# A change to a kernel

A Trainium2 kernel in Tile for eight cores. Each change is traced through the code before it is run; then its result is given, and at the end why.

## The inputs

From the reference program:

~~~python
kernel_name = 'mk_decoder_postln_d1_seqx_r8_f606eb'
~~~

The reference program's inputs, by name, type and shape, before any split over the cores:

~~~text
x: bfloat16 [1, 1024, 128]
ctx_1024: bfloat16 [1, 6404, 128]
L0_attn_qkv_w: bfloat16 [128, 384]
L0_attn_qkv_b: bfloat16 [384]
L0_attn_proj_w: bfloat16 [128, 128]
L0_attn_proj_b: bfloat16 [128]
L0_ffn_gate_w: bfloat16 [8, 128]
L0_ffn_w13_weight: bfloat16 [8, 512, 128]
L0_ffn_w2_weight: bfloat16 [8, 128, 256]
~~~

## The kernel

This version passes the check below.

~~~python
from contextlib import ExitStack
import concourse.bass as bass
from concourse import mybir
from concourse.masks import make_identity
F32 = mybir.dt.float32
F32R = mybir.dt.float32r
F16 = mybir.dt.float16
BF16 = mybir.dt.bfloat16
AF = mybir.ActivationFunctionType
ALU = mybir.AluOpType
AX = mybir.AxisListType
ET = mybir.EngineType
PSUM = bass.MemoryType.PSUM
N = 1024
F = 6404
FM = 6400
NCH = 51
E = 8
SCALE = 8.0 ** -0.5
BETA = 0.89
def input_shard_spec():
    return {}
def kernel(tc, ins, outs):
    nc = tc.nc
    x, ctx = ins["x"], ins["ctx_1024"]
    out = outs[0]
    with (
        tc.tile_pool(name="const", bufs=1) as cp,
        tc.tile_pool(name="work", bufs=1) as wp,
        tc.tile_pool(name="pp", bufs=3) as pp,
        tc.tile_pool(name="gp", bufs=5) as gp,
        tc.tile_pool(name="po", bufs=2, space=PSUM) as po,
        tc.tile_pool(name="pm", bufs=2, space=PSUM) as pm,
        tc.manual_schedule(engines={ET.PE, ET.Activation, ET.DVE, ET.Pool}),
        ExitStack() as es,
    ):
        ps_cm = tc.tile_pool(name="ps", bufs=2, space=PSUM)
        ps = ps_cm.__enter__()
        def mtile(shape, dt=F32, name="m"):
            return pm.tile(shape, dt, name=name, tag="m")
        pid = nc.vector.partition_id()
        xT = cp.tile([128, 1, N], BF16, name="xT")
        nc.sync.dma_start_transpose(out=xT[:], in_=x[0])
        wqkv = cp.tile([128, 384], BF16, name="wqkv")
        nc.scalar.dma_start(out=wqkv[:], in_=ins["L0_attn_qkv_w"][:, :])
        bq = cp.tile([1, 384], BF16, name="bq")
        nc.scalar.dma_start(out=bq[:], in_=ins["L0_attn_qkv_b"][:].unsqueeze(0))
        wpj = cp.tile([128, 128], BF16, name="wpj")
        bp = cp.tile([1, 128], BF16, name="bp")
        bvc = cp.tile([128, 1], BF16, name="bvc")
        gw = cp.tile([128, 8], BF16, name="gw")
        ctxT = cp.tile([128, 1, NCH * 128], BF16, name="ctxT")
        ctxb = cp.tile([128, NCH, 128], BF16, name="ctxb")
        w13T = cp.tile([128, 1, E * 512], BF16, name="w13T")
        w2T = cp.tile([128, 2, E * 128], BF16, name="w2T")
        nc.sync.dma_start_transpose(out=ctxT[:, :, 0:FM], in_=ctx[0, 0:FM])
        nc.sync.dma_start(out=wpj[:], in_=ins["L0_attn_proj_w"][:, :])
        nc.sync.dma_start(out=bp[:], in_=ins["L0_attn_proj_b"][:].unsqueeze(0))
        nc.sync.dma_start(out=bvc[:], in_=ins["L0_attn_qkv_b"][256:384].unsqueeze(1))
        for k in range(5):
            nc.sync.dma_start(
                out=ctxb[:, 10 * k:10 * k + 10, :],
                in_=ctx[0, 1280 * k:1280 * (k + 1)].rearrange("(c p) h -> p c h", p=128),
            )
        idf = cp.tile([128, 128], F32, name="idf")
        make_identity(nc, idf[:])
        tiny = cp.tile([1, 2], F32, name="tiny")
        nc.vector.memset(tiny[:], 0.0)
        warm = cp.tile([128, 256], BF16, name="warm")
        nc.vector.memset(warm[:], 0.0)
        v3 = wp.tile([128, 8, 16, 32], BF16, name="v3")
        nc.gpsimd.memset(v3[:, :, :, 16:32], 1.0)
        nc.scalar.activation(tiny[:, 0:1], tiny[:, 1:2], AF.Exp)
        wt = ps.tile([128, 2, 512], F32, name="wt", tag="s")
        for k in range(13):
            nc.tensor.matmul(wt[:, 0, 0:256], lhsT=warm[:, 0:128], rhs=warm[:, 0:256], start=True, stop=True)
        dirs = cp.tile([128, 2, 8], F32, name="dirs")
        dtmp = [dirs[:, 0], cp.tile([128, 8], F32, name="dt0")[:], cp.tile([128, 8], F32, name="dt1")[:], dirs[:, 1]]
        nc.vector.tensor_reduce(out=dirs[:, 0], in_=idf[:].rearrange("p (g d) -> p d g", d=8), axis=AX.X, op=ALU.add)
        g16 = cp.tile([128, 16], F32, name="g16")
        nc.vector.tensor_reduce(out=g16[:], in_=idf[:].rearrange("p (g d) -> p g d", d=8), axis=AX.X, op=ALU.add)
        for b in range(3):
            a = dtmp[b].rearrange("p (x s y) -> p x s y", s=2, y=1 << b)
            r = dtmp[b + 1].rearrange("p (x s y) -> p x s y", s=2, y=1 << b)
            nc.gpsimd.tensor_add(r[:, :, 0], a[:, :, 0], a[:, :, 1])
            nc.gpsimd.tensor_sub(r[:, :, 1], a[:, :, 0], a[:, :, 1])
        nc.gpsimd.tensor_scalar(dirs[:, 1], dirs[:, 1], 8.0 ** -0.5, None, ALU.mult)
        hb = cp.tile([128, 2, 4, 16], F32, name="hb")
        g4 = g16[:].rearrange("p (t l i) -> p t l i", t=2, l=2)
        dflat = dirs[:].rearrange("p s m -> p (s m)")
        for t in range(2):
            nc.gpsimd.tensor_mul(hb[:, t], dflat.unsqueeze(1).to_broadcast([128, 4, 16]),
                                 g4[:, t, 0, :].unsqueeze(2).to_broadcast([128, 4, 16]))
        lmk = cp.tile([128, 1], F32, name="lmk")
        nc.vector.tensor_reduce(out=lmk[:], in_=g4[:, :, 1, :], axis=AX.XY, op=ALU.add)
        m4 = cp.tile([128, 4], F32, name="m4")
        nc.vector.tensor_reduce(out=m4[:], in_=g4.rearrange("p t l i -> p i t l"), axis=AX.XY, op=ALU.add)
        nml = cp.tile([128, 1], F32, name="nml")
        nc.vector.tensor_scalar_mul(nml[:], lmk[:], -1.0)
        m0 = cp.tile([128, 1], F32, name="m0")
        nc.vector.tensor_scalar(m0[:], lmk[:], -1.0, 1.0, ALU.mult, ALU.add)
        g8 = cp.tile([128, 8], F32, name="g8")
        nc.vector.tensor_reduce(out=g8[:], in_=idf[:].rearrange("p (g m) -> p g m", m=16), axis=AX.X, op=ALU.add)
        bc = cp.tile([128, 2, 2, 4, 8], BF16, name="bc")
        nc.vector.memset(bc[:], 0.0)
        nc.vector.tensor_scalar_mul(bc[:, :, 1, :, 0], g8[:].rearrange("p (t i) -> p t i", t=2), -BETA / 128.0)
        m4f = cp.tile([128, 4, 128], BF16, name="m4f")
        nc.vector.tensor_copy(m4f[:], m4[:].unsqueeze(2).to_broadcast([128, 4, 128]))
        ones = cp.tile([1, 128], BF16, name="ones")
        nc.vector.memset(ones[:], 1.0)
        wq0 = cp.tile([128, 4, 2, 32], BF16, name="wq0")
        nc.vector.memset(wq0[:, :, 1, :], 0.0)
        bq0 = cp.tile([1, 4, 2, 32], BF16, name="bq0")
        nc.vector.memset(bq0[:], 0.0)
        ni0 = cp.tile([128, 128], BF16, name="ni0")
        nc.vector.tensor_scalar(ni0[:], idf[:], m0[:], -1.0, ALU.mult, ALU.mult)
        wk2 = cp.tile([128, 4, 2, 32], BF16, name="wk2")
        wq2 = cp.tile([128, 4, 2, 32], BF16, name="wq2")
        bq2 = cp.tile([1, 4, 2, 32], BF16, name="bq2")
        wq_v = wqkv[:, 0:128].rearrange("p (a c) -> p a c", a=4)
        wk_v = wqkv[:, 128:256].rearrange("p (a c) -> p a c", a=4)
        bq_v = bq[:, 0:128].rearrange("p (a c) -> p a c", a=4)
        for l in range(2):
            nc.vector.tensor_copy(wk2[:, :, l, :], wk_v)
            nc.vector.tensor_copy(wq2[:, :, l, :], wq_v)
            nc.scalar.copy(bq2[:, :, l, :], bq_v)
        nc.scalar.copy(bq0[:, :, 0, :], bq_v)
        def fl(t):
            return t[:].rearrange("p (u t) l c -> p u (t l c)", u=2)
        wk2f, wq2f, wq0f, bq2f, bq0f = fl(wk2), fl(wq2), fl(wq0), fl(bq2), fl(bq0)
        xo = cp.tile([128, 128], BF16, name="xo")
        nc.vector.tensor_copy(xo[:], xT[:, 0, :].rearrange("p (t r) -> p t r", r=8)[:, :, bass.ds(pid, 1)].rearrange("p t r -> p (t r)"))
        nc.vector.tensor_copy(wq0[:, :, 0, :], wq_v)
        onef = cp.tile([128, 128], F32, name="onef")
        mhalf = cp.tile([128, 1], F32, name="mhalf")
        idb = cp.tile([128, 128], BF16, name="idb")
        def late_constants():
            nc.gpsimd.memset(ctxb[:, 50, :], 0.0)
            nc.gpsimd.memset(ctxT[:, 0, FM:], 0.0)
            nc.gpsimd.memset(mhalf[:], -0.5)
            nc.gpsimd.memset(onef[:], 1.0)
            nc.gpsimd.tensor_copy(idb[:], idf[:])
            nc.sync.dma_start(out=ctxb[0:4, 50, :], in_=ctx[0, FM:F])
            with nc.allow_non_contiguous_dma(reason="four columns"):
                nc.sync.dma_start(out=ctxT[:, 0, FM:F], in_=ctx[0, FM:F].rearrange("a b -> b a"))
                nc.sync.dma_start(out=gw[:], in_=ins["L0_ffn_gate_w"][:, :].rearrange("e h -> h e"))
            nc.sync.dma_start_transpose(out=w13T[:], in_=ins["L0_ffn_w13_weight"].rearrange("e i h -> (e i) h"))
            nc.sync.dma_start_transpose(out=w2T[:], in_=ins["L0_ffn_w2_weight"].rearrange("e h i -> (e h) i"))
        kk = wp.tile([128, 2, N], BF16, name="kk")
        kk2 = wp.tile([128, 2, N], BF16, name="kk2")
        qq1 = wp.tile([128, 2, 4, 128], BF16, name="qq1")
        qq2 = wp.tile([128, 2, 4, 128], BF16, name="qq2")
        qh = [wp.tile([128, 128], BF16, name=f"qh{u}") for u in range(2)]
        aq = [wp.tile([128, 128], BF16, name=f"aq{u}") for u in range(2)]
        qz = [wp.tile([128, 128], BF16, name=f"qz{u}") for u in range(2)]
        wc = [wp.tile([128, 128], BF16, name=f"wc{u}") for u in range(2)]
        ma = [wp.tile([128, 1], F32, name=f"ma{u}") for u in range(2)]
        bcf = bc[:].rearrange("p t l i d -> p (t l i d)")
        hbf = hb[:].rearrange("p t i m -> p (t i m)")
        def kproj_mm(u, lo, hi):
            kp = mtile([128, hi - lo], name="kp")
            nc.tensor.matmul(kp[:], lhsT=wk2f[:, u, :], rhs=xT[:, 0, lo:hi], start=True, stop=True)
            return kp
        def khigh(kp, n, eng):
            kh = pp.tile([128, 512], BF16, name="kh")
            if eng is nc.scalar:
                nc.scalar.copy(kh[:, 0:n], kp[:])
            else:
                nc.vector.tensor_copy(kh[:, 0:n], kp[:])
            return kh
        def ksplit(u, lo, hi, kp, kh):
            n = hi - lo
            nc.vector.scalar_tensor_tensor(
                out=kk[:, u, lo:hi], in0=kh[:, 0:n], scalar=nml[:], in1=kp[:], op0=ALU.mult, op1=ALU.add)
            nc.gpsimd.tensor_scalar(kk2[:, u, lo:hi], kh[:, 0:n], m0[:], lmk[:], ALU.mult, ALU.add)
        def kproj(u, lo, hi):
            kp = kproj_mm(u, lo, hi)
            ksplit(u, lo, hi, kp, khigh(kp, hi - lo, nc.vector))
        def kscale(u, kp):
            nc.vector.tensor_reduce(out=ma[u][:], in_=kp[:], axis=AX.X, op=ALU.add, apply_absolute_value=True)
            nc.vector.tensor_scalar(wc[u][:], hbf, ma[u][:], None, ALU.mult)
        def vproj(b):
            vp = mtile([128, 4, 128], name="vp")
            for k in range(4):
                c = 4 * b + k
                nc.tensor.matmul(vp[:, k, :], lhsT=xT[:, 0, 128 * c:128 * (c + 1)], rhs=wqkv[:, 256:384], start=True, stop=True)
            vv = vp[:].rearrange("p c (h d) -> p c h d", d=8)
            sl = slice(4 * b, 4 * b + 4)
            nc.vector.tensor_copy(v3[:, sl, :, 0:8], vv)
            nc.vector.tensor_sub(v3[:, sl, :, 8:16], vv, v3[:, sl, :, 0:8])
        def qproj(u, pool):
            pq = pool.tile([128, 128], F32, name="pq", tag="o" if pool is po else "m")
            nc.tensor.matmul(pq[:], lhsT=wq2f[:, u, :], rhs=xo[:], start=True, stop=False)
            nc.tensor.matmul(pq[:], lhsT=bq2f[:, u, :], rhs=ones[:], start=False, stop=True)
            return pq
        def qsize(u, pool):
            hq = pool.tile([128, 128], F32, name="hq", tag="o" if pool is po else "m")
            nc.tensor.matmul(hq[:], lhsT=wc[u][:], rhs=qh[u][:], start=True, stop=True)
            nc.scalar.activation(aq[u][:], hq[:], AF.Abs)
        def zmat(u, pool):
            z = pool.tile([128, 128], F32, name="z", tag="o" if pool is po else "m")
            nc.tensor.matmul(z[:], lhsT=wq0f[:, u, :], rhs=xo[:], start=True, stop=False)
            nc.tensor.matmul(z[:], lhsT=bq0f[:, u, :], rhs=ones[:], start=False, stop=False)
            nc.tensor.matmul(z[:], lhsT=ni0[:], rhs=qh[u][:], start=False, stop=False)
            nc.tensor.matmul(z[:], lhsT=bcf, rhs=aq[u][:], start=False, stop=True)
            return z
        def expand(dst, src, u):
            nc.vector.tensor_mul(dst[:, u], src[u][:].unsqueeze(1).to_broadcast([128, 4, 128]), m4f[:])
        def S_half(s, u, c, w):
            a, b = ((kk, qq1), (kk2, qq2))[w]
            for t in range(2):
                nc.tensor.matmul(
                    s[:, t, :], lhsT=a[64 * t:64 * t + 64, u, 128 * c:128 * c + 128],
                    rhs=b[64 * t:64 * t + 64, u].rearrange("p i q -> p (i q)"),
                    start=(w == 0), stop=(w == 1))
        def S(u, c):
            s = ps.tile([128, 2, 512], F32, name="s", tag="s")
            S_half(s, u, c, 0)
            S_half(s, u, c, 1)
            return s
        def EXP(s):
            p = pp.tile([128, 2, 512], F16, name="p")
            nc.scalar.activation(p[:], s[:], AF.Exp, scale=SCALE)
            return p
        ops = [None, None]
        def PV(u, c, p):
            if c == 0:
                ops[u] = po.tile([128, 2, 128], F32, name="op", tag="o")
            for t in range(2):
                for i in range(4):
                    nc.tensor.matmul(
                        ops[u][32 * i:32 * i + 32, t, :], lhsT=v3[:, c, 8 * u + 4 * t + i, :],
                        rhs=p[:, t, 128 * i:128 * i + 128],
                        start=(c == 0 and t == 0), stop=(c == 7 and t == 1), skip_group_check=True)
        o = wp.tile([128, 128], F32, name="o")
        def epilogue(u):
            raw = [pp.tile([128, 128], F32, name=f"raw{t}") for t in range(2)]
            tp = mtile([128, 8, 32], name="tp")
            for t in range(2):
                nc.vector.tensor_copy(raw[t][:], ops[u][:, t])
                nc.tensor.transpose(tp[:, 4 * t:4 * t + 4, :], raw[t][:], idf[:])
            if u == 1:
                warm_up(2)
            rd = wp.tile([128, 8], F32, name=f"rd{u}")
            nc.vector.reciprocal(rd[:], tp[:, :, 16])
            t1 = pp.tile([128, 8, 8], F32, name="t1")
            nc.vector.tensor_reduce(out=t1[:], in_=tp[:, :, 0:16].rearrange("p h (s d) -> p h d s", s=2), axis=AX.X, op=ALU.add)
            nc.vector.tensor_mul(o[:, 64 * u:64 * u + 64].rearrange("p (h d) -> p h d", d=8), t1[:],
                                 rd[:].unsqueeze(2).to_broadcast([128, 8, 8]))
        spool = [ps, 1024]
        def warm_up(n):
            wt = spool[0].tile([128, spool[1]], F32, name="wt", tag="s")
            for k in range(n):
                nc.tensor.matmul(wt[:, 0:256], lhsT=warm[:, 0:128], rhs=warm[:, 0:256], start=True, stop=True)
        kp0 = kproj_mm(0, 0, 128)
        pq0 = qproj(0, po)
        kscale(0, kp0)
        kh0 = khigh(kp0, 128, nc.scalar)
        nc.scalar.copy(qh[0][:], pq0[:])
        ksplit(0, 0, 128, kp0, kh0)
        late_constants()
        qsize(0, pm)
        z0 = zmat(0, po)
        expand(qq1, qh, 0)
        nc.scalar.copy(qz[0][:], z0[:])
        kp0 = kproj_mm(0, 128, 512)
        kh0 = khigh(kp0, 384, nc.scalar)
        s_of, p_of = {}, {}
        s_of[0] = ps.tile([128, 2, 512], F32, name="s", tag="s")
        S_half(s_of[0], 0, 0, 0)
        expand(qq2, qz, 0)
        S_half(s_of[0], 0, 0, 1)
        ksplit(0, 128, 512, kp0, kh0)
        vproj(0)
        s_of[1] = S(0, 1)
        def q1():
            pq1 = qproj(1, pm)
            nc.scalar.copy(qh[1][:], pq1[:])
        def k1a():
            kp = kproj_mm(1, 0, 128)
            kh = khigh(kp, 128, nc.vector)
            kscale(1, kp)
            ksplit(1, 0, 128, kp, kh)
        def k1b():
            qsize(1, pm)
        def k1c():
            z1 = zmat(1, pm)
            nc.vector.tensor_copy(qz[1][:], z1[:])
        cs = wp.tile([128, 8], F32, name="cs")
        cjk = wp.tile([128, 1408], BF16, name="cjk")
        def cmax(k):
            nc.vector.tensor_reduce(out=cs[:, k:k + 1], in_=ctxb[:, 10 * k:10 * k + 10, :].rearrange("p c h -> p (c h)"),
                                    axis=AX.X, op=ALU.max, apply_absolute_value=True)
        def csquare():
            nc.scalar.activation(cjk[:], ctxb[:, 40:NCH, :].rearrange("p c h -> p (c h)"), AF.Square, accum_out=cs[:, 4:5])
        def cbound():
            c4 = wp.tile([128, 4], F32, name="c4")
            nc.vector.tensor_mul(c4[:], cs[:, 0:4], cs[:, 0:4])
            nc.vector.tensor_reduce(out=cs[:, 5:6], in_=c4[:], axis=AX.X, op=ALU.max)
            nc.vector.scalar_tensor_tensor(out=cs[:, 6:7], in0=cs[:, 5:6], scalar=128.0, in1=cs[:, 4:5], op0=ALU.mult, op1=ALU.add)
        units = [(u, c) for u in range(2) for c in range(8)]
        side = {
            0: lambda: kproj(0, 512, 1024),
            1: lambda: q1(),
            2: lambda: vproj(1),
            3: lambda: k1a(),
            4: lambda: (k1b(), expand(qq1, qh, 1)),
            5: lambda: (k1c(), kproj(1, 128, 512)),
            6: lambda: (expand(qq2, qz, 1), kproj(1, 512, 1024)),
            8: lambda: cmax(0),
            9: lambda: epilogue(0),
            10: lambda: cmax(1),
            11: lambda: cmax(2),
            12: lambda: cmax(3),
        }
        for n in range(16):
            p_of[n] = EXP(s_of[n])
            if n + 1 >= 2 and n + 1 < 16:
                s_of[n + 1] = S(*units[n + 1])
            if n >= 1:
                PV(*units[n - 1], p_of[n - 1])
            if n in side:
                side[n]()
        bvb = wp.tile([128, 128], BF16, name="bvb")
        nc.gpsimd.tensor_copy(bvb[:], bvc[:].to_broadcast([128, 128]))
        gwf = wp.tile([128, 8], F32, name="gwf")
        nc.gpsimd.tensor_copy(gwf[:], gw[:])
        PV(*units[15], p_of[15])
        csquare()
        warm_up(2)
        epilogue(1)
        y = po.tile([128, 128], F32, name="y", tag="o")
        nc.tensor.matmul(y[:], lhsT=xo[:], rhs=idb[:], start=True, stop=False)
        nc.tensor.matmul(y[:], lhsT=bvb[:], rhs=wpj[:], start=False, stop=False)
        nc.tensor.matmul(y[:], lhsT=ones[:], rhs=bp[:], start=False, stop=False)
        warm_up(3)
        nc.scalar.activation(tiny[:, 0:1], tiny[:, 1:2], AF.Gelu_apprx_tanh)
        oT = mtile([128, 128], name="oT")
        nc.tensor.transpose(oT[:], o[:], idf[:])
        warm_up(3)
        oh = wp.tile([128, 128], BF16, name="oh")
        ol = wp.tile([128, 128], BF16, name="ol")
        cbound()
        nc.scalar.copy(oh[:], oT[:])
        nc.vector.tensor_sub(ol[:], oT[:], oh[:])
        nc.tensor.matmul(y[:], lhsT=oh[:], rhs=wpj[:], start=False, stop=False)
        nc.tensor.matmul(y[:], lhsT=ol[:], rhs=wpj[:], start=False, stop=True)
        ca = mtile([128, 1], name="ca")
        nc.tensor.matmul(ca[:], lhsT=onef[:], rhs=cs[:, 6:7], start=True, stop=True)
        warm_up(11)
        ps_cm.__exit__(None, None, None)
        px = es.enter_context(tc.tile_pool(name="px", bufs=4, space=PSUM))
        spool[:] = [px, 512]
        def layernorm(src, dst, between=None):
            st = pp.tile([128, 6], F32, name="st")
            nc.vector.bn_stats(st[:], src)
            mv = pp.tile([128, 2], F32, name="mv")
            nc.vector.bn_aggr(mv[:], st[:])
            ve = pp.tile([128, 1], F32, name="ve")
            nc.vector.tensor_scalar_add(ve[:], mv[:, 1:2], 1e-5)
            rs = pp.tile([128, 1], F32, name="rs")
            nc.gpsimd.tensor_tensor(rs[:], ve[:], mhalf[:], ALU.pow)
            xc = pp.tile([128, 128], F32, name="xc")
            nc.vector.tensor_scalar_sub(xc[:], src, mv[:, 0:1])
            if between is not None:
                between()
            nc.vector.tensor_scalar_mul(dst, xc[:], rs[:])
        al = wp.tile([128, 1], F32, name="al")
        ia = wp.tile([128, 1], F32, name="ia")
        def hscale():
            ci = wp.tile([128, 1], F32, name="ci")
            nc.vector.tensor_scalar_max(ci[:], ca[:], 1e-30)
            nc.vector.reciprocal(ci[:], ci[:])
            nc.vector.tensor_scalar(al[:], ci[:], 450.0, 1.0, ALU.mult, ALU.min)
            nc.vector.reciprocal(ia[:], al[:])
        x1 = wp.tile([128, 128], F32, name="x1")
        layernorm(y[:], x1[:])
        x1T = mtile([128, 128], name="x1T")
        nc.tensor.transpose(x1T[:], x1[:], idf[:])
        xh = wp.tile([128, 128], BF16, name="xh")
        xl = wp.tile([128, 128], BF16, name="xl")
        warm_up(2)
        nc.scalar.copy(xh[:], x1T[:])
        nc.vector.tensor_sub(xl[:], x1T[:], xh[:])
        hscale()
        acc = po.tile([128, 128], F32, name="acc", tag="o")
        nu = (NCH + 3) // 4
        def S2(k):
            n = min(4, NCH - 4 * k)
            s = px.tile([128, 4, 128], F32, name="s2", tag="s")
            order = ([(w, j) for w in range(2) for j in range(n)] if k == 0
                     else [(w, j) for j in range(n) for w in range(2)])
            for w, j in order:
                c = 4 * k + j
                nc.tensor.matmul(s[:, j, :], lhsT=ctxT[:, 0, 128 * c:128 * c + 128], rhs=(xh, xl)[w][:],
                                 start=(w == 0 and (j == 0 or k > 0)), stop=(w == 1), skip_group_check=(k == 0))
            return s
        def GH(k, s):
            n = min(4, NCH - 4 * k)
            g = gp.tile([128, 4, 128], F32, name="g")
            nc.scalar.activation(g[:, 0:n], s[:, 0:n], AF.Gelu_apprx_tanh)
            h = gp.tile([128, 4, 128], F16, name="h")
            nc.vector.scalar_tensor_tensor(out=h[:, 0:n], in0=s[:, 0:n], scalar=al[:], in1=g[:, 0:n],
                                           op0=ALU.mult, op1=ALU.mult)
            return h
        def AV(k, h):
            n = min(4, NCH - 4 * k)
            for j in range(n):
                c = 4 * k + j
                nc.tensor.matmul(acc[:], lhsT=h[:, j, :], rhs=ctxb[:, c, :], start=(c == 0), stop=(c == NCH - 1))
        hk = {}
        for k in range(nu + 3):
            if k < nu:
                hk[k] = GH(k, S2(k))
            if k >= 3:
                AV(k - 3, hk[k - 3])
        nc.scalar.activation(tiny[:, 0:1], tiny[:, 1:2], AF.Silu)
        y2 = wp.tile([128, 128], F32, name="y2")
        warm_up(14)
        nc.vector.scalar_tensor_tensor(out=y2[:], in0=acc[:], scalar=ia[:], in1=x1[:], op0=ALU.mult, op1=ALU.add)
        x2 = wp.tile([128, 128], F32, name="x2")
        layernorm(y2[:], x2[:])
        ev = wp.tile([128, 8, 128], BF16, name="ev")
        with tc.collective(replica_groups=[list(range(8))], shared_outs=[ev[:]], sems=1) as cc:
            (recv,) = cc.sems
            x2T = mtile([128, 128], name="x2T")
            nc.tensor.transpose(x2T[:], x2[:], idf[:])
            warm_up(2)
            x2b = wp.tile([128, 128], BF16, name="x2b")
            x2f = wp.tile([128, 128], F32, name="x2f")
            nc.scalar.copy(x2b[:], x2T[:])
            nc.vector.tensor_copy(x2f[:], x2T[:])
            gus, sis, acs, oes, tes = {}, {}, {}, {}, {}
            def GU(e):
                gus[e] = px.tile([128, 4, 128], F32, name="gu", tag="s")
                for j in range(4):
                    col = e * 512 + 128 * j
                    nc.tensor.matmul(gus[e][:, j, :], lhsT=w13T[:, 0, col:col + 128], rhs=x2b[:], start=True, stop=True)
            def SILU(e):
                sis[e] = gp.tile([128, 2, 128], F32, name="si")
                nc.scalar.activation(sis[e][:], gus[e][:, 0:2, :], AF.Silu)
            def MUL(e):
                acs[e] = gp.tile([128, 2, 128], BF16, name="ac")
                nc.vector.tensor_mul(acs[e][:], gus[e][:, 2:4, :], sis[e][:])
            def OE(e):
                if e % 2 == 0:
                    oe = po.tile([128, 2, 128], F32, name="oe", tag="o")
                    oes[e], oes[e + 1] = oe[:, 0], oe[:, 1]
                for j in range(2):
                    nc.tensor.matmul(oes[e], lhsT=acs[e][:, j, :], rhs=w2T[:, j, 128 * e:128 * e + 128],
                                     start=(j == 0), stop=(j == 1))
            def SCL(e):
                tes[e] = gp.tile([128, 128], BF16, name="te")
                nc.scalar.activation(tes[e][:], oes[e], AF.Copy, scale=cw[:, e:e + 1])
            def SUM(e):
                nc.tensor.matmul(ym[:], lhsT=idb[:], rhs=tes[e][:], start=(e == 0), stop=(e == 5))
            GU(0)
            lg = mtile([128, 8], name="lg")
            nc.tensor.matmul(lg[:], lhsT=x2f[:], rhs=gwf[:], start=True, stop=True)
            GU(1)
            GU(2)
            GU(3)
            ym = mtile([128, 128], name="ym")
            for e in range(4):
                SILU(e)
            lg3 = lg[:].rearrange("p (g e) -> p g e", e=2)
            lp = wp.tile([128, 4, 2], F32, name="lp")
            nc.vector.tensor_copy(lp[:], lg3)
            gm8 = wp.tile([128, 4, 2], F32, name="gm8")
            nc.vector.tensor_max(gm8[:], lp[:, :, 0:1].to_broadcast([128, 4, 2]), lp[:, :, 1:2].to_broadcast([128, 4, 2]))
            gt = wp.tile([128, 8], F32, name="gt")
            nc.vector.max(gt[:], gm8[:].rearrange("p g e -> p (g e)"))
            mk = wp.tile([128, 8], F32, name="mk")
            nc.vector.tensor_scalar(mk[:], gm8[:].rearrange("p g e -> p (g e)"), gt[:, 2:3], -1e30, ALU.is_lt, ALU.mult)
            lm = wp.tile([128, 8], F32, name="lm")
            nc.vector.tensor_add(lm[:], lp[:].rearrange("p g e -> p (g e)"), mk[:])
            MUL(0)
            t8 = wp.tile([128, 8], F32, name="t8")
            nc.vector.max(t8[:], lm[:])
            MUL(1)
            df = wp.tile([128, 1], F32, name="df")
            nc.vector.tensor_sub(df[:], t8[:, 0:1], t8[:, 1:2])
            th = wp.tile([128, 1], F32, name="th")
            nc.scalar.activation(th[:], df[:], AF.Tanh, scale=0.5)
            MUL(2)
            c2 = wp.tile([128, 8], F32, name="c2")
            nc.vector.tensor_scalar(c2[:], lm[:], t8[:, 1:2], None, ALU.is_ge)
            MUL(3)
            w2s = wp.tile([128, 1], F32, name="w2s")
            nc.vector.tensor_scalar(w2s[:], th[:], -0.5, 0.5, ALU.mult, ALU.add)
            c1 = wp.tile([128, 8], F32, name="c1")
            nc.vector.tensor_scalar(c1[:], lm[:], t8[:, 0:1], th[:], ALU.is_ge, ALU.mult)
            cw = wp.tile([128, 8], F32, name="cw")
            nc.vector.scalar_tensor_tensor(out=cw[:], in0=c2[:], scalar=w2s[:], in1=c1[:], op0=ALU.mult, op1=ALU.add)
            for e in range(4):
                GU(e + 4)
                OE(e)
                SILU(e + 4)
                MUL(e + 4)
            for e in range(4):
                SCL(e)
            SUM(0)
            SUM(1)
            OE(4)
            OE(5)
            SUM(2)
            SUM(3)
            OE(6)
            OE(7)
            for e in range(4, 6):
                SCL(e)
                SUM(e)
            ya = wp.tile([128, 128], F32, name="ya")
            nc.vector.tensor_add(ya[:], ym[:], x2[:])
            yb = wp.tile([128, 128], F32, name="yb")
            nc.vector.scalar_tensor_tensor(out=yb[:], in0=oes[6], scalar=cw[:, 6:7], in1=ya[:], op0=ALU.mult, op1=ALU.add)
            y3 = wp.tile([128, 128], F32, name="y3")
            nc.vector.scalar_tensor_tensor(out=y3[:], in0=oes[7], scalar=cw[:, 7:8], in1=yb[:], op0=ALU.mult, op1=ALU.add)
            x3 = wp.tile([128, 128], BF16, name="x3")
            layernorm(y3[:], x3[:])
            cc.remote_dma_broadcast_einops(ev[:], x3[:], remote_sem=recv, repeat="R p f -> S p R f")
            cc.wait_inc(recv, 16, acquire=[ev[:]])
        nc.sync.dma_start(out=out[0].rearrange("(p r) f -> p r f", r=8), in_=ev[:])
~~~

## The check

Each version is built for the chip and then run in the instruction-level simulator with its race detector on. The run must end, and the outputs must be finite and agree with the reference within bounds. A version can fail by a data race, a semaphore race, a deadlock, NaN or inf, wrong values, a read of memory that it has not written, or a refusal by the build. The simulator fills memory that was never written with NaN and refuses most reads of bytes that still belong to an earlier tile. Tile gives a tile its slot at its first write; tiles of one tag take their slots in the order in which the code first writes them, while other ready work may be reordered; a deadlock over slots is found when the kernel is built.

## Change 1, to the kernel above

~~~diff
--- before.py
+++ after.py
@@ -18,6 +18,8 @@
 E = 8
 SCALE = 8.0 ** -0.5
 BETA = 0.89
+DEN_LO = 1e-3
+DEN_HI = 1e8
 def input_shard_spec():
     return {}
 def kernel(tc, ins, outs):
@@ -233,6 +235,7 @@
                         rhs=p[:, t, 128 * i:128 * i + 128],
                         start=(c == 0 and t == 0), stop=(c == 7 and t == 1), skip_group_check=True)
         o = wp.tile([128, 128], F32, name="o")
+        safe = wp.tile([128, 16], F32, name="safe")
         def epilogue(u):
             raw = [pp.tile([128, 128], F32, name=f"raw{t}") for t in range(2)]
             tp = mtile([128, 8, 32], name="tp")
@@ -243,10 +246,15 @@
                 warm_up(2)
             rd = wp.tile([128, 8], F32, name=f"rd{u}")
             nc.vector.reciprocal(rd[:], tp[:, :, 16])
+            dn = wp.tile([128, 8], F32, name=f"dn{u}")
+            nc.vector.tensor_copy(dn[:], tp[:, :, 16])
             t1 = pp.tile([128, 8, 8], F32, name="t1")
             nc.vector.tensor_reduce(out=t1[:], in_=tp[:, :, 0:16].rearrange("p h (s d) -> p h d s", s=2), axis=AX.X, op=ALU.add)
             nc.vector.tensor_mul(o[:, 64 * u:64 * u + 64].rearrange("p (h d) -> p h d", d=8), t1[:],
                                  rd[:].unsqueeze(2).to_broadcast([128, 8, 8]))
+            dc = wp.tile([128, 8], F32, name=f"dc{u}")
+            nc.vector.tensor_scalar(dc[:], dn[:], DEN_LO, DEN_HI, ALU.max, ALU.min)
+            nc.vector.tensor_tensor(safe[:, 8 * u:8 * u + 8], dc[:], dn[:], ALU.is_equal)
         spool = [ps, 1024]
         def warm_up(n):
             wt = spool[0].tile([128, spool[1]], F32, name="wt", tag="s")
@@ -347,6 +355,8 @@
         nc.tensor.matmul(y[:], lhsT=ol[:], rhs=wpj[:], start=False, stop=True)
         ca = mtile([128, 1], name="ca")
         nc.tensor.matmul(ca[:], lhsT=onef[:], rhs=cs[:, 6:7], start=True, stop=True)
+        nsafe = mtile([1, 16], name="nsafe")
+        nc.tensor.matmul(nsafe[:], lhsT=onef[:, 0:1], rhs=safe[:], start=True, stop=True)
         warm_up(11)
         ps_cm.__exit__(None, None, None)
         px = es.enter_context(tc.tile_pool(name="px", bufs=4, space=PSUM))
@@ -361,9 +371,9 @@
             rs = pp.tile([128, 1], F32, name="rs")
             nc.gpsimd.tensor_tensor(rs[:], ve[:], mhalf[:], ALU.pow)
             xc = pp.tile([128, 128], F32, name="xc")
-            nc.vector.tensor_scalar_sub(xc[:], src, mv[:, 0:1])
             if between is not None:
                 between()
+            nc.vector.tensor_scalar_sub(xc[:], src, mv[:, 0:1])
             nc.vector.tensor_scalar_mul(dst, xc[:], rs[:])
         al = wp.tile([128, 1], F32, name="al")
         ia = wp.tile([128, 1], F32, name="ia")
@@ -374,7 +384,54 @@
             nc.vector.tensor_scalar(al[:], ci[:], 450.0, 1.0, ALU.mult, ALU.min)
             nc.vector.reciprocal(ia[:], al[:])
         x1 = wp.tile([128, 128], F32, name="x1")
-        layernorm(y[:], x1[:])
+        nsum = wp.tile([1, 1], F32, name="nsum")
+        unsafe = wp.tile([1, 1], mybir.dt.int32, name="unsafe")
+        def count():
+            nc.vector.tensor_reduce(out=nsum[:], in_=nsafe[:], axis=AX.X, op=ALU.add)
+            nc.vector.tensor_scalar(unsafe[:], nsum[:], -1.0, 2048.0, ALU.mult, ALU.add)
+        layernorm(y[:], x1[:], count)
+        flag = nc.values_load(unsafe[0:1, 0:1], engines=(ET.PE, ET.Activation, ET.DVE, ET.Pool), min_val=0, max_val=2048,
+                              skip_runtime_bounds_check_because="2048 minus a count of at most 2048 ones")
+        with tc.If(flag != 0, preferred_fallthrough_block=False):
+            for h in range(16):
+                u, t, i = h // 8, h // 4 % 2, h % 4
+                rows = slice(64 * t, 64 * t + 64)
+                sx = [px.tile([128, 512], F32, name="sx", tag="s") for _ in range(2)]
+                for b in range(2):
+                    for w, (ka, qa) in enumerate(((kk, qq1), (kk2, qq2))):
+                        nc.tensor.matmul(sx[b][:], lhsT=qa[rows, u, i, :], rhs=ka[rows, u, 512 * b:512 * b + 512],
+                                         start=(w == 0), stop=(w == 1))
+                mx = pp.tile([128, 4], F32, name="mx")
+                for b in range(2):
+                    nc.vector.tensor_reduce(out=mx[:, b:b + 1], in_=sx[b][:], axis=AX.X, op=ALU.max)
+                nc.vector.tensor_max(mx[:, 2:3], mx[:, 0:1], mx[:, 1:2])
+                nc.vector.tensor_scalar_mul(mx[:, 3:4], mx[:, 2:3], -SCALE)
+                pr = gp.tile([128, 2, 512], F32, name="pr")
+                pt = gp.tile([128, 2, 512], F16, name="pt")
+                for b in range(2):
+                    nc.scalar.activation(pr[:, b, :], sx[b][:], AF.Exp, bias=mx[:, 3:4], scale=SCALE)
+                for b in range(2):
+                    tx = px.tile([128, 512], F32, name="tx", tag="s")
+                    for k in range(4):
+                        nc.tensor.transpose(tx[:, 128 * k:128 * k + 128], pr[:, b, 128 * k:128 * k + 128], idf[:])
+                    nc.vector.tensor_copy(pt[:, b, :], tx[:])
+                ox = px.tile([128, 32], F32, name="ox", tag="s")
+                for c in range(8):
+                    nc.tensor.matmul(ox[:], lhsT=pt[:, c // 4, 128 * (c % 4):128 * (c % 4) + 128], rhs=v3[:, c, h, :],
+                                     start=(c == 0), stop=(c == 7))
+                rx = pp.tile([128, 1], F32, name="rx")
+                nc.vector.reciprocal(rx[:], ox[:, 16:17])
+                os = pp.tile([128, 8], F32, name="os")
+                nc.vector.tensor_reduce(out=os[:], in_=ox[:, 0:16].rearrange("p (s d) -> p d s", s=2), axis=AX.X, op=ALU.add)
+                nc.vector.tensor_scalar_mul(o[:, 8 * h:8 * h + 8], os[:], rx[:])
+            yx = px.tile([128, 128], F32, name="yx", tag="s")
+            oTx = px.tile([128, 128], F32, name="oTx", tag="s")
+            nc.tensor.transpose(oTx[:], o[:], idf[:])
+            nc.scalar.copy(oh[:], oTx[:])
+            nc.vector.tensor_sub(ol[:], oTx[:], oh[:])
+            for k, (a, b) in enumerate(((xo, idb), (bvb, wpj), (ones, bp), (oh, wpj), (ol, wpj))):
+                nc.tensor.matmul(yx[:], lhsT=a[:], rhs=b[:], start=(k == 0), stop=(k == 4))
+            layernorm(yx[:], x1[:])
         x1T = mtile([128, 128], name="x1T")
         nc.tensor.transpose(x1T[:], x1[:], idf[:])
         xh = wp.tile([128, 128], BF16, name="xh")
~~~

### Trace

1. The diff in order.
- Constants `DEN_LO`, `DEN_HI`.
- `safe`, a new [128, 16] F32 tile in `wp`.
- `epilogue`: new `dn{u}` and `dc{u}`; one more read of `tp`; eight columns of `safe` written per call.
- `nsafe`: a new tile of tag `m` (pool `pm`, 2 banks) and one matmul, between `ca` and `x1T`.
- `layernorm`: `xc` moves behind `between()`.
- `nsum`, `unsafe` (int32), `count`, `values_load`, `tc.If`.
- If body: `px` tiles `sx`, `tx`, `ox`, `yx`, `oTx` of tag `s`; `gp` tiles `pr`, `pt`; `pp` tiles `mx`, `rx`, `os`; rewrites of `o`, `oh`, `ol`, `x1`.

2. Denominator test. `tensor_copy(dn[:], tp[:, :, 16])` reads the column that `reciprocal` already reads, after both transposes filled `tp` (t=0: heads 0-3, t=1: heads 4-7). `dc` is `dn` clamped, and `is_equal` gives 1.0 where the clamp did nothing. All operands are SBUF tiles starting at partition 0, so the two-input VectorE instruction mixes no quadrants. u=0 writes `safe[:, 0:8]`, u=1 writes `safe[:, 8:16]`. All 16 columns exist before the matmul.

3. Does the extra `tp` read hold a bank too long? It precedes `t1`, which was already the last `tp` reader, so `tp` is released where it was.

4. `nsafe`: lhsT `onef[:, 0:1]` is [128, 1], rhs [128, 16], output [1, 16], 64 bytes of one bank. Both operands are F32, and contraction is over 128 partitions. `onef` comes from `late_constants`, `safe` from both epilogues. Each column sums ones to at most 128, exact in fp32; `start=True` overwrites older contents of the bank.

5. Slots of tag `m`. First-write order near the change: `tp`(u=1), `oT`, `ca`, `nsafe`, `x1T`. `oT` takes one slot, `ca` the other. `nsafe` needs `oT` released; its readers are `nc.scalar.copy(oh[:], oT[:])` and `nc.vector.tensor_sub(ol[:], ...)`, both ahead in the text. They wait for nothing after `nsafe`, so PE gets past.

6. `x1T` is the suspicious one. `ca` is read only in `hscale()`, which follows `tensor_sub(xl[:], x1T[:], ...)` on VectorE. Could `x1T` be made to wait for `ca`'s slot? In strict alternation (`oT` 0, `ca` 1, `nsafe` 0, `x1T` 1) it would: the transpose waits for `hscale`, VectorE sits before it at `xl`, and `xl` waits for the transpose. That is a cycle. But slots come from a free pool at the first write, not from a fixed rotation. By then `nsafe` has had its only reader, the `tensor_reduce` in `count`, placed before the If. Its bank is free, and `x1T` takes that one while `ca` keeps its own. The cycle does not form under that rule.

7. The order inside `layernorm`. For `y`, VectorE now issues `bn_stats`, `bn_aggr`, `ve`, `nsum`, `unsafe`, `xc`, then the final scale. `nsum` waits for `nsafe`, which PE issues after `ca`. `ca` waits for `cs[:, 6:7]` from `cbound`, on VectorE well earlier. No wait points back. Other calls pass `between=None`, so their order is unchanged. `y` stays live until `xc`, and `acc` is written only later, with the other `po` slot also available after `op1`.

8. The flag. `nsum` adds 16 values to 2048.0 when all are safe; `-1.0 * 2048 + 2048.0` is exactly 0, and any smaller count gives a positive integer below 2^24. The write to int32 is in SBUF, so the PSUM write-dtype rule is not involved. The bounds 0 to 2048 hold. The four engines listed are those of the body: PE, ScalarE, VectorE, and Pool for the `pow`. The SP queue has no instruction in the body. The loads read a tile that VectorE wrote; they are tracked accesses, including VectorE's own load.

9. Is the branch taken? A denominator sums 1024 exponentials; moderate scores give about 10^3, between 1e-3 and 1e8. The inputs' magnitudes are not printed, so both paths need to be right. Not taken: `x1` from the first `layernorm` stands, and every later reader finds it written.

10. The body, h=0: u=0, t=0, i=0, rows 0-63. h=6: u=0, t=1, i=2, rows 64-127. h=15: u=1, t=1, i=3. `sx[b]` is 512 fp32, one bank, from lhsT [64, 128] and rhs [64, 512]; w=0 starts and w=1 stops. The terms `kk`·`qq1` and `kk2`·`qq2` are those of `S_half` with the operands exchanged, so queries are on partitions. `v3[:, c, h, :]` with h = 8u+4t+i matches `PV`, and `o[:, 8 * h:8 * h + 8]` matches the epilogue's columns.

11. Softmax. `mx` columns 0-1 are written, then 2, then 3, each before its read. `exp(SCALE*s - SCALE*max)` is at most about 1, so `pt` in F16 is finite. Column 16 of `v3` is 1.0 and supplies the denominator. In the `tx` transposes four 128-column slices fill one bank, F32 in and out. The F16 by BF16 matmul has two non-fp32 operands.

12. `px` slots: `sx0`, `sx1`, `tx0`, `tx1` fill four; `ox` waits for a bank whose reader precedes it (`sx0` after its Exp). For h=1 the two `sx` need banks released by earlier reads. After the loop `oTx` is written before `yx`; both fit. PSUM remains 2 `po` + 2 `pm` + 4 `px` = 8 banks, and `px` opens after `ps` closes. `warm_up(11)` is the last user of the old banks, before `sx`.

13. Space. `pr` is 4096 B and `pt` 2048 B, times five: 30720 B. Existing use is roughly 50 KiB in `cp`, 35 in `wp`, 16 in `pp` and 24 in `gp`. With the growth it is near 155 KiB, well under the roughly 208 KiB that the Trainium skill's SBUF page gives as usable.

14. Names. The body rebinds `u`, `t`, `i`, `h`, `k`, `a`, `b`. `GH`, `AV`, `PV` and `S2` use their own parameters or locals, so no closure changes meaning. `bvb`, `idb`, `oh`, `ol` exist before the If. Rewriting `oh` and `ol` must wait for the matmuls into `y`, a tracked write-after-read.

15. Different cores may take different branches, but the body holds no collective; the exchange through `ev` follows it.

16. Weighing. The riskiest new access is the first write of `x1T`, with `ca` still live. It closes because `count` reads `nsafe` before the If, freeing a bank from a free pool. The remaining uncertainty is how the If meets the manual schedule, which no printed line decides. No fault follows from the printed lines; the forecast is a pass.

Verdict before the run: it passes the check (chance of passing: 71 in 100).

### Result

The version passed the check.

## Why change 1 passed

A near version deadlocked:

~~~text
concourse.bass_interp.DeadlockException: Deadlock detected!
Tile ox_723 (needed by I-695, BassTileConditionalBlock from kernel.py::395) is waiting for a slot of tag 'm' of pool 'pm' (bufs=2); only 1 of that tag's slots is held (by ca_651), but this control-flow block can't start until as many are free as its body uses.
If the tiles on a line above must be live at the same time, raise bufs= for their tag or give some of them another tag.
Core 0, ins I-1374, InstMatmult from kernel.py::436 deadlocked waiting for instruction I-1372, InstTensorScalarPtr from kernel.py::377 to complete in instruction I-1374
[cut]
~~~

From that version to this one:

~~~diff
--- before.py
+++ after.py
@@ -416,5 +416,5 @@
                         nc.tensor.transpose(tx[:, 128 * k:128 * k + 128], pr[:, b, 128 * k:128 * k + 128], idf[:])
                     nc.vector.tensor_copy(pt[:, b, :], tx[:])
-                ox = mtile([128, 32], name="ox")
+                ox = px.tile([128, 32], F32, name="ox", tag="s")
                 for c in range(8):
                     nc.tensor.matmul(ox[:], lhsT=pt[:, c // 4, 128 * (c % 4):128 * (c % 4) + 128], rhs=v3[:, c, h, :],
@@ -425,6 +425,6 @@
                 nc.vector.tensor_reduce(out=os[:], in_=ox[:, 0:16].rearrange("p (s d) -> p d s", s=2), axis=AX.X, op=ALU.add)
                 nc.vector.tensor_scalar_mul(o[:, 8 * h:8 * h + 8], os[:], rx[:])
-            yx = mtile([128, 128], name="yx")
-            oTx = mtile([128, 128], name="oTx")
+            yx = px.tile([128, 128], F32, name="yx", tag="s")
+            oTx = px.tile([128, 128], F32, name="oTx", tag="s")
             nc.tensor.transpose(oTx[:], o[:], idf[:])
             nc.scalar.copy(oh[:], oTx[:])
~~~

The place most likely to break is the set of PSUM slots the `tc.If` body needs while `ca` is still held. `ca` is read only in `hscale()`, which follows the block, so it occupies one of the two `m` slots of `pm` throughout.

The near version shows the consequence. It took `ox`, `yx` and `oTx` from `mtile`, and the message says the block "can't start until as many are free as its body uses": one slot was held by `ca_651`, and the body used two. The block waited for `ca`, whose reader comes after it.

In this version those three tiles use `px`, `tag="s"`. The body takes no `m` slot, so `ca` may stay. `px` has four buffers, and no `px` tile outside the body is live across it: `S2` comes later, and the earlier `warm_up` calls used `ps`. All four can be free at entry. Inside, `ox` reuses a bank whose reader precedes it.

The deciding rule, that a control-flow block enters only when its slots are free, comes from the message. After the block, `x1T` needs one `m` slot beside `ca`; `count()` reads `nsafe` before the `If`, which frees it.

On a chip. No chip run of this version is shown, and a pass in the simulator leaves that open.

The trace in hindsight. The forecast was right. Step 12 decided it by placing the body's tiles in `px`, but it treated slots only as reused inside the body; the entry rule the near message states was missed. Step 6 closes the `x1T` risk soundly. Step 12's "`oTx` is written before `yx`" holds: the transpose precedes the `yx` matmuls. Step 13's existing-use figures are rough but hold: in `cp`, `ctxT` and `ctxb` take 13056 B each, `w13T` 8192 and `w2T` 4096, together 37.5 KiB, and the other tiles bring it to about 49 KiB, so "roughly 50 KiB" and the conclusion stand. Step 16's open doubt, how the If meets the manual schedule, is settled for this build. Whether the branch was taken is not shown.

To carry over. When a conditional block is added, count per pool tag the slots its body uses against those held by tiles whose last reader comes after the block.
